# A change to a kernel

A Trainium2 kernel in raw Bass. Each change is traced through the code before it is run; then its result is given, and at the end why.

## The inputs

The reference program's inputs, by name, type and shape:

~~~text
L0_attn_hidden_states: float32 [32, 256, 128]
L0_attn_Wq: float32 [128, 128]
L0_attn_Wk: float32 [128, 128]
L0_attn_Wv: float32 [128, 128]
L0_attn_Wg: float32 [128, 128]
L0_attn_Wo: float32 [128, 128]
L0_attn_lepe_w: float32 [128, 1, 5]
L0_attn_lepe_b: float32 [128]
L0_ffn_W: float32 [128, 128]
L0_ffn_Wp: float32 [32, 128]
L0_ffn_bp: float32 [32]
L0_ffn_sim: float32 [32, 4]
L0_ffn_temp: float32 [1]
L0_ffn_Wd0: float32 [1, 128]
L0_ffn_Wu0: float32 [128, 1]
L0_ffn_Wd1: float32 [2, 128]
L0_ffn_Wu1: float32 [128, 2]
L0_ffn_Wd2: float32 [4, 128]
L0_ffn_Wu2: float32 [128, 4]
L0_ffn_Wd3: float32 [8, 128]
L0_ffn_Wu3: float32 [128, 8]
L1_attn_W: float32 [128, 384]
L1_attn_b: float32 [384]
L1_ffn_w_gate: float32 [16, 128]
L1_ffn_w1_e: float32 [16, 64, 128]
L1_ffn_w3_e: float32 [16, 64, 128]
L1_ffn_w2_e: float32 [16, 128, 64]
L1_ffn_w1_s: float32 [128, 128]
L1_ffn_w3_s: float32 [128, 128]
L1_ffn_w2_s: float32 [128, 128]
~~~

## The kernel

This version passes the check below. Parts that the changes do not touch are left out, as marked.

~~~python
from contextlib import ExitStack
import numpy as np
import concourse.bass as bass
from concourse import mybir
ALU = mybir.AluOpType
ACT = mybir.ActivationFunctionType
AX = mybir.AxisListType
F32 = mybir.dt.float32
F32R = mybir.dt.float32r
BF16 = mybir.dt.bfloat16
P = 128
SEQ = 256
TILES = 4
BLOCK = TILES * P
SEQS = BLOCK // SEQ
HEADS, HD = 8, 16
TAPS = 5
PROJ, RANKS = 32, (1, 2, 4, 8)
RANK_SUM, RANK_PAD = sum(RANKS), 16
SUB = 32
EXPERTS, GROUPS, EF = 16, 4, 64
CHUNKS = EXPERTS * EF // P
UNITS = P // EXPERTS
KV = P + HEADS
CVW = P + 1
LARGE = 3.0e38
LOGITS = PROJ + len(RANKS)
ALLCH = CHUNKS + 1
EPS = 1e-5
CLAMP_MAX = float(np.log(1.0 / 0.01))
# ... lines 31 to 33 left out
WEIGHT_COLS = {}
CONST_COLS = {}
def _place(table, parts):
    at = 0
# ... lines 38 to 41 left out
N_WEIGHT = _place(WEIGHT_COLS, [("w1", ALLCH * P), ("w3", ALLCH * P), ("qk", 2 * P), ("g", P), ("v", P), ("base", P),
                                ("proj", PROJ), ("logit", len(RANKS)), ("down", RANK_PAD), ("cq", P), ("ck", P),
                                ("cv", P), ("gate", EXPERTS)])
W_LATE, W_SPLIT = WEIGHT_COLS["w3"][1], WEIGHT_COLS["v"][1]
W_SMALL = WEIGHT_COLS["down"][1] - WEIGHT_COLS["proj"][0]
N_CONST = _place(CONST_COLS, [("w2", ALLCH * P), ("sel_exp", CHUNKS * P), ("ident", P), ("wo", P), ("cos", BLOCK),
# ... lines 48 to 53 left out
C_LATE = CONST_COLS["sel_exp"][1]
LATE_LOADS = 2 + EXPERTS
def n_is(n, least):
    return not isinstance(n, int) or n >= least
class Signal:
    def __init__(self, sem, per):
        self.sem, self.per = sem, per
    def at(self, n, k=None):
# ... lines 62 to 67 stand in the diff
    return not (isinstance(n, int) and n == 0)
def build(nc, x_dram, weight_dram, whole_dram, out_dram):
# ... lines 70 to 75 stand in the diff
    out_view = out_dram.rearrange("(n t p) d -> n p t d", t=TILES, p=P)
    with ExitStack() as ctx:
        def sb(name, shape, dt=F32):
            return ctx.enter_context(nc.sbuf_tensor(name, shape, dt))
        def sig(name, per=1):
            return Signal(ctx.enter_context(nc.semaphore(name)), per)
        bank = [ctx.enter_context(nc.psum_tensor(f"bank{i}", [P, BLOCK], F32)) for i in range(8)]
        GB, UB, CB, YB = bank[0:4]
        A0, A1 = bank[4:6]
        B0, B1 = bank[6:8]
        w_raw = sb("w_raw", [P, N_WEIGHT])
        w_hi = sb("w_hi", [P, W_SPLIT], F32R)
        w_lo = sb("w_lo", [P, W_SPLIT], F32R)
        whole = sb("whole", [P, N_CONST])
# ... lines 90 to 98 left out
        def routed(ap):
            return ap[:, 0:CHUNKS * P].rearrange("p (c e r) -> p c e r", e=EXPERTS, r=UNITS)
        def shared(name):
            a, b = WEIGHT_COLS[name]
            return w_raw[:, a + CHUNKS * P:b]
        def const(name, parts=P):
            a, b = CONST_COLS[name]
# ... lines 106 to 111 stand in the diff
        sim_sq = sb("sim_sq", [PROJ, 4])
        sim_n2 = sb("sim_n2", [PROJ, 4])
        sim_rn = sb("sim_rn", [PROJ, 4])
        sim_s = sb("sim_s", [PROJ, 4])
        b_logit = sb("b_logit", [P, LOGITS])
# ... lines 117 to 128 left out
        x3 = [sb(f"x3_{i}", [P, TILES, P]) for i in range(2)]
# ... lines 130 to 146 left out
        res = {k: sb(f"res{k}", [P, TILES, P]) for k in (0, 2, 3)}
        stats = [sb(f"stats{k}", [P, TILES, 6]) for k in range(4)]
# ... lines 149 to 152 left out
        x1, x2, x4 = (sb(name, [P, TILES, P]) for name in ("x1", "x2", "x4"))
# ... lines 154 to 170 left out
        down_x = sb("down_x", [P, TILES, 3, SUB])
        downT = sb("downT", [3 * SUB, BLOCK], F32R)
        up_x = sb("up_x", [3 * SUB, P], F32R)
# ... lines 174 to 208 left out
        comb = sb("comb", [P, TILES, P])
        silu = sb("silu", [P, 2, BLOCK])
        gu = sb("gu", [P, 2, BLOCK])
# ... lines 212 to 218 stand in the diff
        p_qk, p_v, p_g, p_kv = sig("p_qk", 2), sig("p_v"), sig("p_g"), sig("p_kv")
        p_qT, p_vT, p_num = sig("p_qT"), sig("p_vT"), sig("p_num", SEQS)
        p_aT, p_y = sig("p_aT"), sig("p_y")
        v_rope, g_qk, a_v, a_g = sig("v_rope", 6), sig("g_qk", 2), sig("a_v"), sig("a_g")
        v_kv, a_qT, a_vT, a_tap, v_conv = sig("v_kv"), sig("a_qT"), sig("a_vT", SEQS), sig("a_tap"), sig("v_conv", TAPS - 1)
        a_mean, a_cent = sig("a_mean"), sig("a_cent", SEQS)
        v_den, v_rden, v_att = sig("v_den", SEQS), sig("v_rden"), sig("v_att", SEQS)
        v_mix, g_oT = sig("v_mix", SEQS), sig("g_oT")
        v_res = {k: sig(f"v_res{k}", TILES if k == 2 else 1) for k in (0, 2, 3)}
        v_st = [sig(f"v_st{k}", TILES) for k in range(4)]
        g_ln = [sig(f"g_ln{k}", 10 if k == 0 else 11) for k in range(4)]
        v_x1, a_x2, a_x3 = sig("v_x1", TILES), sig("a_x2", TILES), sig("a_x3", TILES)
        a_x4 = sig("a_x4", TILES)
# ... lines 232 to 236 left out
        a_cq, v_cv, v_max, g_max, a_exp, a_pT, v_rinv = (sig("a_cq"), sig("v_cv", 2), sig("v_max", 4), sig("g_max", 4),
                                                         sig("a_exp", 4), sig("a_pT", 2), sig("v_rinv"))
        p_fold, a_fold, v_fold = sig("p_fold"), sig("a_fold"), sig("v_fold")
        R_MASKED, R_TOP = 13, 17
        p_gate, a_ez, v_r, p_cT = sig("p_gate"), sig("a_ez"), sig("v_r", 29), sig("p_cT")
        p_G, p_U, p_w2 = sig("p_G", ALLCH), sig("p_U", ALLCH), sig("p_w2", ALLCH)
        a_silu, v_gu, v_hid = sig("a_silu", ALLCH), sig("v_gu", ALLCH), sig("v_hid", CHUNKS)
# ... lines 244 to 252 stand in the diff
            nc.sync.dma_start(whole[:, a + CHUNKS * P:b], whole_dram[:, a + CHUNKS * P:b]).then_inc(late_in.sem, 16)
            for e in range(EXPERTS):
                rows, cols = e * EF % P, a + e * EF // P * P
                nc.sync.dma_start(whole[e * UNITS:(e + 1) * UNITS, a:a + CHUNKS * P].rearrange("p (c d) -> p c d", d=P),
                                  whole_dram[rows:rows + EF, cols:cols + P].rearrange("(c r) d -> r c d", r=UNITS)
                                  ).then_inc(late_in.sem, 16)
            def load_after(n, half):
                sp.wait_ge(v_res[0].sem, v_res[0].at(n))
                nc.sync.dma_start(x_in[:, half], x_view[n + 2]).then_inc(x_ld[half].sem, 16)
            def store(n):
                sp.wait_ge(a_x4.sem, a_x4.at(n))
                nc.sync.dma_start(out_view[n], x4[:]).then_inc(x_st.sem, 16)
# ... lines 265 to 270 left out
            sp.wait_ge(x_st.sem, x_st.at(blocks - 1))
        @block.tensor
        def _(pe):
            mm = nc.tensor.matmul
# ... lines 275 to 280 left out
            def transpose_tiles(out, src, eye, parts=P):
                for t in range(TILES):
                    last = nc.tensor.transpose(out[0:parts, t * P:(t + 1) * P], src(t), eye)
                return last
# ... lines 285 to 304 stand in the diff
                mm3(A1[:], hi("v"), lo("v"), x0T_hi[:], x0T_lo[:]).then_inc(p_vT.sem, 1)
            def a_qk(n):
                for h, b in ((0, A0), (1, A1)):
                    if h == 1:
                        pe.wait_ge(a_vT.sem, a_vT.at(n))
                    for i in range(2):
                        xh, xl = tile(x0T_hi, 2 * h + i), tile(x0T_lo, 2 * h + i)
                        out = b[:, i * 2 * P:(i + 1) * 2 * P]
                        mm(out, xh, hi("qk"), start=True, stop=False)
                        mm(out, xh, lo("qk"), start=False, stop=False)
                        last = mm(out, xl, hi("qk"), start=False, stop=True)
                    last.then_inc(p_qk.sem, 1)
            def a_g_(n):
# ... lines 318 to 323 stand in the diff
                    for i in range(2):
                        last = mm(A1[:, s * SEQ:s * SEQ + KV], qk[:, 2 * s + i, P:2 * P], v_one[:, 2 * s + i, :],
                           start=i == 0, stop=i == 1)
                last.then_inc(p_kv.sem, 1)
            def a_v_(n):
                pe.wait_ge(a_cent.sem, a_cent.at(n))
                pe.wait_ge(v_rope.sem, v_rope.at(n))
                transpose_tiles(A1, lambda t: tile(v_cent, t), ident).then_inc(p_v.sem, 1)
            def a_qT_(n):
                pe.wait_ge(a_g.sem, a_g.at(n))
                pe.wait_ge(g_qk.sem, g_qk.at(n))
                transpose_tiles(A0, lambda t: qk[:, t, 0:P], ident).then_inc(p_qT.sem, 1)
            def a_num_(n):
                pe.wait_ge(a_qT.sem, a_qT.at(n))
                pe.wait_ge(v_kv.sem, v_kv.at(n))
                for s, b in ((0, A0), (1, A1)):
                    for i in range(2):
                        last = mm(b[:, i * SEQ:i * SEQ + KV], tile(qT, 2 * s + i), kv_m[:, s, :], start=True, stop=True)
                    last.then_inc(p_num.sem, 1)
            def a_aT(n):
# ... lines 344 to 349 stand in the diff
                last.then_inc(p_y.sem, 1)
            def b_xT(n):
# ... lines 352 to 357 stand in the diff
                a, b = WEIGHT_COLS["proj"][0], WEIGHT_COLS["down"][1]
                w = b - a
                for t in range(TILES):
                    last = mm(B0[:, t * w:(t + 1) * w], tile(xT[1], t), w_raw[:, a:b], start=True, stop=True)
                last.then_inc(p_small.sem, 1)
            def b_dnT(n):
                pe.wait_ge(v_down.sem, v_down.at(n))
                transpose_tiles(B0, lambda t: down_x[:, t].rearrange("p a r -> p (a r)"), ident, parts=3 * SUB).then_inc(p_dnT.sem, 1)
            def b_up(n):
# ... lines 367 to 372 stand in the diff
                last.then_inc(p_up.sem, 1)
            def c_xT(n):
# ... lines 375 to 380 stand in the diff
                pe.wait_ge(v_fold.sem, 3)
                wqT, wkT = foldT[:, 0:P], foldT[:, P:2 * P]
                mm(B1[:, 0:P], wqT, wkT, start=True, stop=True)
                mm(B1[:, P:P + 1], wkT, const("bcq"), start=True, stop=True)
                mm(B1[:, P + 1:P + 2], wqT, const("bck"), start=True, stop=True)
                mm(B1[:, P + 2:P + 3], const("ones"), b_qk[:], start=True, stop=True).then_inc(p_fold.sem, 1)
            def c_project(n):
# ... lines 388 to 390 left out
                mm(B1[:], m_qk[:], xT[2][:], start=True, stop=True).then_inc(p_cq.sem, 1)
            def c_value(n, half):
# ... lines 393 to 396 left out
                for i in range(2):
                    last = mm(b[:, i * SEQ:i * SEQ + CVW], tile(xT[2], 2 * half + i), w_cv[:], start=True, stop=True)
# ... lines 399 to 407 left out
            def c_pT(n):
                for s, b in ((0, B0), (1, B1)):
                    pe.wait_ge(a_exp.sem, a_exp.at(n, 2 * s + 2))
                    for i in range(3):
                        last = nc.tensor.transpose(b[:, i * P:(i + 1) * P], prob[:, s, i * P:(i + 1) * P], ident)
                    last.then_inc(p_pT.sem, 1)
            def c_av(n):
                pe.wait_ge(a_pT.sem, a_pT.at(n))
                for s in range(SEQS):
                    mm(tile(B1, 2 * s), probT[:, s, 0:P], cv[:, 2 * s, 0:P], start=True, stop=True)
                    mm(tile(B1, 2 * s + 1), probT[:, s, P:2 * P], cv[:, 2 * s, 0:P], start=True, stop=False)
                    last = mm(tile(B1, 2 * s + 1), probT[:, s, 2 * P:3 * P], cv[:, 2 * s + 1, 0:P], start=False, stop=True)
                last.then_inc(p_av.sem, 1)
            def r_xT(n, odd):
                pe.wait_ge(a_x3.sem, a_x3.at(n))
                transpose_tiles(B1, lambda t: x3[odd][:, t], ident).then_inc(p_xT[3].sem, 1)
            def r_gate(n):
                pe.wait_ge(a_x3h.sem, a_x3h.at(n))
                for t in range(TILES):
                    last = mm(B1[:, t * EXPERTS:(t + 1) * EXPERTS], tile(xT[3], t), raw("gate"), start=True, stop=True)
                last.then_inc(p_gate.sem, 1)
            def d_cT(n):
# ... lines 430 to 432 left out
                transpose_tiles(CB, lambda t: comb[:, t], ident).then_inc(p_cT.sem, 1)
            def d_hidden(n, odd, c):
# ... lines 435 to 441 stand in the diff
                    pe.wait_ge(a_silu.sem, a_silu.at(n, c))
                w = c * P, (c + 1) * P
# ... lines 444 to 447 left out
            def d_down(n, c):
                if c < CHUNKS:
# ... lines 450 to 452 left out
                if c == 0 and started(n):
                    pe.wait_ge(v_res[3].sem, v_res[3].at(n - 1))
# ... lines 455 to 460 stand in the diff
                if a: a_xT_(i, odd, load)
                if d: d_hidden(i - 3, 1 - odd, 0)
                if c: c_scores(i - 2)
                if d: d_cT(i - 3)
                if a: a_vT_(i)
# ... lines 466 to 474 stand in the diff
                if d: d_hidden(i - 3, 1 - odd, 2)
                if a: a_kv(i)
                if d: d_hidden(i - 3, 1 - odd, 3)
                if d: d_down(i - 3, 1)
                if a: a_qT_(i)
                if d: d_hidden(i - 3, 1 - odd, 4)
# ... lines 481 to 495 left out
                if d: d_hidden(i - 3, 1 - odd, 8)
                if b: c_xT(i - 1)
                if d: d_down(i - 3, 7)
                if b: c_project(i - 1)
# ... lines 500 to 519 stand in the diff
                act.wait_ge(p_fold.sem, 2)
                fn(m_qk[:], B1[:, 0:P], ACT.Copy, scale=C_SCALE).then_inc(a_fold.sem, 1)
                fn(r_b[:], B1[:, P:P + 1], ACT.Copy, scale=C_SCALE).then_inc(a_fold.sem, 1)
                fn(w_cv[:, P:CVW], B1[:, P + 1:P + 2], ACT.Copy, scale=C_SCALE).then_inc(a_fold.sem, 1)
                fn(b_cv[:, P:CVW], B1[:, P + 2:P + 3], ACT.Copy, scale=C_SCALE).then_inc(a_fold.sem, 1)
            def split_late():
                act.wait_ge(late_in.sem, LATE_LOADS * 16)
                for name in ("w1", "w3"):
                    fn(routed(hi(name)), by_unit(name), ACT.Copy).then_inc(setup_a.sem, 1)
                    fn(hi(name, CHUNKS * P), shared(name), ACT.Copy).then_inc(setup_a.sem, 1)
            def copy_xT(n, k, b):
                act.wait_ge(p_xT[k].sem, p_xT[k].at(n))
                fn(xT[k][:], b[:], ACT.Copy).then_inc(a_xT[k].sem, 1)
# ... lines 533 to 544 left out
            def a_g_(n):
                act.wait_ge(p_g.sem, p_g.at(n))
                fn(gT[:], A0[:], ACT.Copy).then_inc(a_g.sem, 1)
            def a_qT_(n):
                act.wait_ge(p_qT.sem, p_qT.at(n))
                fn(qT[:], A0[:], ACT.Copy).then_inc(a_qT.sem, 1)
            def a_vT_(n):
                act.wait_ge(p_vT.sem, p_vT.at(n))
                for s in range(SEQS):
                    fn(vT[:, s, 2:2 + SEQ], A1[:, s * SEQ:(s + 1) * SEQ], ACT.Identity,
                       accum_out=v_sum[:, s:s + 1]).then_inc(a_vT.sem, 1)
                act.wait_ge(a_vT.sem, a_vT.at(n))
                fn(neg_mean[:], v_sum[:], ACT.Copy, scale=-1.0 / SEQ).then_inc(a_mean.sem, 1)
                act.wait_ge(a_mean.sem, a_mean.at(n))
                for s in range(SEQS):
# ... lines 560 to 565 stand in the diff
                act.wait_ge(v_b.sem, v_b.at(n, B_LOGITS))
                fn(lg_e[:], lg_s[:], ACT.Exp).then_inc(a_b.sem, 1)
            def b_small(n):
                act.wait_ge(p_small.sem, p_small.at(n))
                fn(small[:].rearrange("p t c -> p (t c)"), B0[:, 0:TILES * W_SMALL], ACT.Copy).then_inc(a_small.sem, 1)
            def b_dnT(n):
                act.wait_ge(p_dnT.sem, p_dnT.at(n))
                fn(downT[:], B0[0:3 * SUB, :], ACT.Copy).then_inc(a_dnT.sem, 1)
            def c_query(n):
# ... lines 575 to 577 left out
                fn(cqT[:], B1[:], ACT.Identity, bias=r_b[:]).then_inc(a_cq.sem, 1)
# ... lines 579 to 585 left out
            def c_pT(n):
                for s, b in ((0, B0), (1, B1)):
                    act.wait_ge(p_pT.sem, p_pT.at(n, s + 1))
                    fn(probT[:, s, :], b[:, 0:3 * P], ACT.Copy).then_inc(a_pT.sem, 1)
            def c_norm(n, odd):
                act.wait_ge(g_ln[2].sem, g_ln[2].at(n))
                for t in range(TILES):
# ... lines 593 to 598 stand in the diff
                for t in range(TILES):
                    fn(x4[:, t, :], res[3][:, t, :], ACT.Identity, scale=rstd[3][:, t:t + 1],
                       bias=shift[3][:, t:t + 1]).then_inc(a_x4.sem, 1)
            def r_hi(n, odd):
                act.wait_ge(p_xT[3].sem, p_xT[3].at(n))
                fn(xT[3][:], B1[:], ACT.Copy).then_inc(a_xT[3].sem, 1)
                fn(x3T_hi[odd][:], B1[:], ACT.Copy).then_inc(a_x3h.sem, 1)
            def r_exp(n):
                act.wait_ge(p_gate.sem, p_gate.at(n))
                fn(ez[:], B1[:, 0:TILES * EXPERTS], ACT.Exp, scale=-1.0).then_inc(a_ez.sem, 1)
            def d_silu(n, c):
                act.wait_ge(p_G.sem, p_G.at(n, c + 1))
                if c > 1 or started(n):
                    act.wait_ge(v_gu.sem, v_gu.at(n, max(c - 1, 0)))
                fn(silu[:, c % 2], GB[:], ACT.Silu).then_inc(a_silu.sem, 1)
# ... lines 614 to 619 stand in the diff
                if c: c_pT(i - 2)
# ... lines 621 to 626 stand in the diff
                if d: d_silu(i - 3, 2)
                if d: d_silu(i - 3, 3)
                if second(i): split_late()
                if c: c_norm(i - 2, odd)
# ... lines 631 to 644 left out
                if first_turn(i): fold_keys()
            for i in range(turns):
                turn(i, i % 2)
        @block.vector
# ... lines 649 to 686 stand in the diff
            def heads(ap):
                return ap.rearrange("p (h d) -> p h d", d=HD)
            def tiles(ap):
                return ap.rearrange("p (t d) -> p t d", t=TILES)
            def per_tile(ap, w=4):
                return ap.unsqueeze(2).broadcast_to([P, TILES, w])
            def all_tiles(ap, w=4):
# ... lines 694 to 699 stand in the diff
                    tt(rope_c[:, h], b[:], const("cos"), ALU.mult).then_inc(v_rope.sem, 1)
                    tt(out[:, :, 0:half], src[:, :, half:HD], sin[:, :, 0:half], ALU.mult).then_inc(v_rope.sem, 1)
                    tt(out[:, :, half:HD], src[:, :, 0:half], sin[:, :, half:HD], ALU.mult).then_inc(v_rope.sem, 1)
            def a_kv(n):
                dve.wait_ge(p_kv.sem, p_kv.at(n))
                kv = A1[:].rearrange("p (s c) -> p s c", s=SEQS)
                first, end = CONST_COLS["hmask"][0], CONST_COLS["hmask8"][1]
                mask = whole[:, first:end].unsqueeze(1).broadcast_to([P, SEQS, KV])
                tt(kv_m[:], kv[:, :, 0:KV], mask, ALU.mult).then_inc(v_kv.sem, 1)
# ... lines 709 to 722 left out
            def a_mix(n):
# ... lines 724 to 726 left out
                for s in range(SEQS):
                    stt(mixT[:, s * SEQ:(s + 1) * SEQ], A0[:, s * SEQ:(s + 1) * SEQ], neg_mean[:, s:s + 1], conv[:, s],
                        ALU.subtract, ALU.add).then_inc(v_mix.sem, 1)
            def norm_stats(k, n):
                dve.wait_ge(v_res[k].sem, v_res[k].at(n))
                for t in range(TILES):
                    nc.vector.bn_stats(stats[k][:, t, :], res[k][:, t, :]).then_inc(v_st[k].sem, 1)
            def a_layer_norm(n):
                dve.wait_ge(g_ln[0].sem, g_ln[0].at(n))
                for t in range(TILES):
                    ts(x1[:, t, :], res[0][:, t, :], mean[0][:, t:t + 1], rstd[0][:, t:t + 1],
                       ALU.subtract, ALU.mult).then_inc(v_x1.sem, 1)
            def a_res(n, half):
                dve.wait_ge(p_y.sem, p_y.at(n))
                tt(res[0][:], x_in[:, half], tiles(A1[:]), ALU.add).then_inc(v_res[0].sem, 1)
                norm_stats(0, n)
# ... lines 743 to 748 stand in the diff
                    bb(1)
                    tt(proj_sq[:], proj_b[:, :, 0:PROJ], proj_b[:, :, 0:PROJ], ALU.mult).then_inc(v_b.sem, 1)
                    bb(2)
                    red(proj_n2[:], proj_sq[:], AX.X, ALU.add).then_inc(v_b.sem, 1)
                    bb(3)
                    ts(proj_n2c[:], proj_n2[:], 1e-24, None, ALU.max).then_inc(v_b.sem, 1)
            def b_logits(n):
                bb = lambda k: dve.wait_ge(v_b.sem, v_b.at(n, k))
                dve.wait_ge(g_b.sem, g_b.at(n))
                tt(lg[:], proj_b[:, :, PROJ:LOGITS], per_tile(proj_rn[:]), ALU.mult).then_inc(v_b.sem, 1)
# ... lines 759 to 827 left out
                    stt(groups(g_tie[:]), groups(g_diff[:]), 0.0, all_tiles(const("before"), GROUPS * GROUPS),
                        ALU.is_equal, ALU.mult).then_inc(v_r.sem, 1)
# ... lines 830 to 864 left out
            def r_combine(n):
# ... lines 866 to 896 left out
                tt(comb[:].rearrange("p t (e r) -> p t e r", r=UNITS), wsel[:].unsqueeze(3).broadcast_to(each),
                   winv[:].unsqueeze(2).unsqueeze(3).broadcast_to(each), ALU.mult).then_inc(v_r.sem, 1)
            def d_gu(n, c):
                dve.wait_ge(a_silu.sem, a_silu.at(n, c + 1))
                dve.wait_ge(p_U.sem, p_U.at(n, c + 1))
                if c < CHUNKS:
                    tt(gu[:, c % 2], silu[:, c % 2], UB[:], ALU.mult).then_inc(v_gu.sem, 1)
                else:
                    dve.wait_ge(p_w2.sem, p_w2.at(n, c - 1))
                    tt(hid[:, c % 2], silu[:, c % 2], UB[:], ALU.mult).then_inc(v_gu.sem, 1)
            def d_hid(n, c):
                dve.wait_ge(v_gu.sem, v_gu.at(n, c + 1))
                dve.wait_ge(p_cT.sem, p_cT.at(n))
# ... lines 910 to 916 stand in the diff
                tt(res[3][:], x3[odd][:], tiles(YB[:]), ALU.add).then_inc(v_res[3].sem, 1)
                norm_stats(3, n)
            def turn(i, odd):
                a, b, c, d, e = live(i), live(i - 1), live(i - 2), live(i - 3), live(i - 4)
                if c: c_max(i - 2)
                if d: d_gu(i - 3, 0)
# ... lines 923 to 929 stand in the diff
                if d: d_hid(i - 3, 1)
                if a: conv_tap(i, 1)
# ... lines 932 to 966 left out
                if first_turn(i): fold_bias()
            for i in range(turns):
                turn(i, i % 2)
# ... lines 970 to 982 stand in the diff
                    tt(qk[:, 2 * h:2 * h + 2, :].rearrange("p t d -> p (t d)"), rope_c[:, h], rope_s[:, h],
                       ALU.add).then_inc(g_qk.sem, 1)
            def a_gate(n):
                pool.wait_ge(v_mix.sem, v_mix.at(n))
# ... lines 987 to 992 stand in the diff
                    tt(out, in0, in1, op).then_inc(g_ln[k].sem, 1)
                    count[0] += 1
                    if chained:
                        pool.wait_ge(g_ln[k].sem, g_ln[k].at(n, count[0]))
                put(m[:, 0], st[:, :, 1], st[:, :, 4], ALU.add, False)
                put(m[:, 1], st[:, :, 1], st[:, :, 4], ALU.subtract, False)
# ... lines 999 to 1016 left out
            def b_norm(n):
                pool.wait_ge(v_b.sem, v_b.at(n, B_NORM2))
                tt(proj_rn[:], proj_n2c[:], const("neg_half"), ALU.pow).then_inc(g_b.sem, 1)
            def x0_lo(n):
                pool.wait_ge(a_x0h.sem, a_x0h.at(n))
                pool.wait_ge(a_xT[0].sem, a_xT[0].at(n))
                tt(x0T_lo[:], xT[0][:], x0T_hi[:].bitcast(F32), ALU.subtract).then_inc(g_x0l.sem, 1)
            def x3_lo(n, odd):
                pool.wait_ge(a_xT[3].sem, a_xT[3].at(n))
                pool.wait_ge(a_x3h.sem, a_x3h.at(n))
                tt(x3T_lo[odd][:], xT[3][:], x3T_hi[odd][:].bitcast(F32), ALU.subtract).then_inc(g_x3l.sem, 1)
            def turn(i, odd):
                a, b, c, d, e = live(i), live(i - 1), live(i - 2), live(i - 3), live(i - 4)
# ... lines 1030 to 1035 stand in the diff
                if a: a_gate(i)
                if b: ln_of(1, i - 1)
                if c: x3_lo(i - 2, odd)
# ... lines 1039 to 1041 left out
def _constants():
# ... lines 1043 to 1057 left out
    c["before"] = np.tile((g[None, :] < g[:, None]).reshape(1, -1), (P, 1))
# ... lines 1059 to 1062 left out
    for name, value in (("zero", 0.0), ("half", 0.5), ("neg_half", -0.5), ("quarter", 0.25), ("inv_p", 1.0 / P),
                        ("eps", EPS)):
        lo, up = CONST_COLS[name]
        c[name] = np.full((P, up - lo), value)
    return c
def _fill(width, table, parts):
    out = np.zeros((P, width), np.float32)
    for name, a in parts.items():
        lo, up = table[name]
        out[:a.shape[0], lo:lo + a.shape[1]] = a
    return out
def kernel(**inputs):
# ... lines 1075 to 1083 left out
    up = np.zeros((3, SUB, P), np.float32)
    up[:, 0:RANK_SUM] = np.concatenate([ffn(f"Wu{i}").T for i in range(4)], axis=0)
    up = up.reshape(3 * SUB, P)
# ... lines 1087 to 1092 left out
    whole = _constants()
# ... lines 1094 to 1112 left out
~~~

## The check

Each version is built for the chip and then run in the instruction-level simulator with its race detector on. The run must end, and the outputs must be finite and agree with the reference within bounds. A version can fail by a data race, a semaphore race, a deadlock, NaN or inf, wrong values, a read of memory that it has not written, or a refusal by the build. The simulator fills memory that was never written with NaN and refuses most reads of bytes that still belong to an earlier tile.

## Change 1, to the kernel above

~~~diff
--- before.py
+++ after.py
@@ -62,6 +62,8 @@
         return n * self.per + (self.per if k is None else k)
 def second(i):
     return isinstance(i, int) and i == 1
+def early(i):
+    return isinstance(i, int) and i < 3
 def first_turn(i):
     return isinstance(i, int) and i == 0
 def started(n):
@@ -70,6 +72,8 @@
     blocks = x_dram.shape[0] // BLOCK
     turns = blocks + 4
     assert blocks % 2 == 0
+    def is_last(n):
+        return isinstance(n, int) and n == blocks - 1
     def live(n):
         return not isinstance(n, int) or 0 <= n < blocks
     x_view = x_dram.rearrange("(n t p) d -> n p t d", t=TILES, p=P)
@@ -106,6 +110,10 @@
             return whole[0:parts, a:b]
         ident = const("ident")
         mask = sb("mask", [P, 3 * P])
+        spare = sb("spare", [P, 3 * P])
+        early_exp = sb("early_exp", [P, 1])
+        last_mv, last_rstd = sb("last_mv", [P, TILES, 2]), sb("last_rstd", [P, TILES])
+        last_var = sb("last_var", [P, TILES])
         neg_s = sb("neg_s", [P, SEQS, 3 * P])
         clamp_t = sb("clamp_t", [P, 1])
         escale = sb("escale", [P, 1])
@@ -212,7 +220,11 @@
         hid = sb("hid", [P, 2, BLOCK])
         w_in, k_in, late_in, x_st = sig("w_in"), sig("k_in"), sig("late_in"), sig("x_st", 16)
         x_ld = [sig(f"x_ld{i}", 16) for i in range(2)]
-        setup_v, setup_a, setup_p, setup_g = sig("setup_v"), sig("setup_a"), sig("setup_p"), sig("setup_g")
+        setup_v, setup_a, setup_g = sig("setup_v"), sig("setup_a"), sig("setup_g")
+        p_sim, v_sim, a_sim, g_sim, id_in = sig("p_sim"), sig("v_sim"), sig("a_sim"), sig("g_sim"), sig("id_in")
+        V_SIM = 10
+        p_half, v_fin, v_last = sig("p_half"), sig("v_fin"), sig("v_last", TILES)
+        setup_w = sig("setup_w")
         p_xT = [sig(f"p_x{k}T") for k in range(4)]
         a_xT = [sig(f"a_x{k}T") for k in range(4)]
         a_x0h, g_x0l, a_x3h, g_x3l = sig("a_x0h"), sig("g_x0l"), sig("a_x3h"), sig("g_x3l")
@@ -244,9 +256,11 @@
         block = ctx.enter_context(nc.Block())
         @block.sync
         def _(sp):
-            nc.sync.dma_start(whole[:, C_LATE:], whole_dram[:, C_LATE:]).then_inc(k_in.sem, 16)
+            i, j = CONST_COLS["ident"]
+            nc.sync.dma_start(whole[:, i:j], whole_dram[:, i:j]).then_inc(id_in.sem, 16)
             nc.sync.dma_start(x_in[:, 0], x_view[0]).then_inc(x_ld[0].sem, 16)
             nc.sync.dma_start(w_raw[:, W_LATE:], weight_dram[:, W_LATE:]).then_inc(w_in.sem, 16)
+            nc.sync.dma_start(whole[:, j:], whole_dram[:, j:]).then_inc(k_in.sem, 16)
             nc.sync.dma_start(x_in[:, 1], x_view[1]).then_inc(x_ld[1].sem, 16)
             nc.sync.dma_start(w_raw[:, 0:W_LATE], weight_dram[:, 0:W_LATE]).then_inc(late_in.sem, 16)
             a, b = CONST_COLS["w2"]
@@ -285,20 +299,27 @@
             def raw(name, a=0, b=None):
                 first, end = WEIGHT_COLS[name]
                 return w_raw[:, first + a:(end if b is None else first + b)]
-            pe.wait_ge(k_in.sem, 16)
-            pe.wait_ge(setup_v.sem, 1)
-            mm(A0[0:PROJ, 0:4], const("ones", PROJ)[:, 0:PROJ], sim_sq[:], start=True, stop=True).then_inc(setup_p.sem, 1)
-            pe.wait_ge(setup_v.sem, 7)
-            mm(A1[:, 0:4], const("wp", PROJ), sim_s[:], start=True, stop=True)
-            mm(B0[:, 0:4], const("bprep", PROJ), sim_s[:], start=True, stop=True).then_inc(setup_p.sem, 1)
-            pe.wait_ge(setup_v.sem, 13)
-            pe.wait_ge(setup_a.sem, 3)
+            def warm():
+                mm(YB[:, 0:SEQ], spare[:, 0:P], spare[:, P:3 * P], start=True, stop=True)
+            pe.wait_ge(setup_w.sem, 1)
+            for _ in range(3):
+                warm()
+            pe.wait_ge(id_in.sem, 16)
+            def sim_norm():
+                pe.wait_ge(v_sim.sem, 1)
+                mm(B0[0:PROJ, 0:4], const("ones", PROJ)[:, 0:PROJ], sim_sq[:], start=True, stop=True).then_inc(p_sim.sem, 1)
+            def sim_project():
+                pe.wait_ge(v_sim.sem, 6)
+                mm(B1[:, 0:4], const("wp", PROJ), sim_s[:], start=True, stop=True)
+                mm(B1[:, 4:8], const("bprep", PROJ), sim_s[:], start=True, stop=True).then_inc(p_sim.sem, 1)
             def a_xT_(n, half, load):
                 pe.wait_ge(x_ld[half].sem, x_ld[half].at(load))
                 if started(n):
                     pe.wait_ge(v_mix.sem, v_mix.at(n - 1))
                 transpose_tiles(A0, lambda t: x_in[:, half, t], ident).then_inc(p_xT[0].sem, 1)
             def a_vT_(n):
+                if not started(n):
+                    pe.wait_ge(setup_v.sem, 1)
                 pe.wait_ge(g_x0l.sem, g_x0l.at(n))
                 if started(n):
                     pe.wait_ge(v_res[0].sem, v_res[0].at(n - 1))
@@ -318,6 +339,8 @@
                 pe.wait_ge(v_rope.sem, v_rope.at(n, 3))
                 mm3(A0[:], hi("g"), lo("g"), x0T_hi[:], x0T_lo[:]).then_inc(p_g.sem, 1)
             def a_kv(n):
+                if not started(n):
+                    pe.wait_ge(setup_g.sem, 4)
                 pe.wait_ge(g_qk.sem, g_qk.at(n))
                 pe.wait_ge(a_v.sem, a_v.at(n))
                 for s in range(SEQS):
@@ -344,6 +367,8 @@
                 pe.wait_ge(v_att.sem, v_att.at(n))
                 transpose_tiles(A0, lambda t: att[:, t], ident).then_inc(p_aT.sem, 1)
             def a_out(n):
+                if not started(n):
+                    pe.wait_ge(k_in.sem, 16)
                 pe.wait_ge(g_oT.sem, g_oT.at(n))
                 for t in range(TILES):
                     last = mm(tile(A1, t), tile(oT, t), const("wo"), start=True, stop=True)
@@ -352,6 +377,8 @@
                 pe.wait_ge(v_x1.sem, v_x1.at(n))
                 if started(n):
                     pe.wait_ge(a_pT.sem, a_pT.at(n - 1, 1))
+                else:
+                    pe.wait_ge(v_sim.sem, V_SIM)
                 transpose_tiles(B0, lambda t: x1[:, t], ident).then_inc(p_xT[1].sem, 1)
             def b_small(n):
                 pe.wait_ge(a_xT[1].sem, a_xT[1].at(n))
@@ -367,6 +394,8 @@
                 pe.wait_ge(a_dnT.sem, a_dnT.at(n))
                 if started(n):
                     pe.wait_ge(a_ez.sem, a_ez.at(n - 1))
+                else:
+                    pe.wait_ge(a_sim.sem, 2)
                 for t in range(TILES):
                     mm(tile(B1, t), tile(xT[1], t), raw("base"), start=True, stop=False)
                     last = mm(tile(B1, t), tile(downT, t), up_x[:], start=False, stop=True)
@@ -375,6 +404,8 @@
                 pe.wait_ge(a_x2.sem, a_x2.at(n))
                 transpose_tiles(B0, lambda t: x2[:, t], ident).then_inc(p_xT[2].sem, 1)
             def fold_keys():
+                pe.wait_ge(w_in.sem, 16)
+                pe.wait_ge(v_sim.sem, V_SIM)
                 nc.tensor.transpose(B0[:, 0:P], raw("cq"), ident)
                 nc.tensor.transpose(B0[:, P:2 * P], raw("ck"), ident).then_inc(p_fold.sem, 1)
                 pe.wait_ge(a_fold.sem, 1)
@@ -435,7 +466,7 @@
                 xh, xl = x3T_hi[odd], x3T_lo[odd]
                 if c == 0 and not started(n):
                     pe.wait_ge(late_in.sem, LATE_LOADS * 16)
-                    pe.wait_ge(setup_v.sem, 13 + 4)
+                    pe.wait_ge(setup_v.sem, 1 + 4)
                 if c == 0:
                     pe.wait_ge(g_x3l.sem, g_x3l.at(n))
                 if c > 0 or started(n):
@@ -455,6 +486,8 @@
                 a = CONST_COLS["w2"][0] + c * P
                 for t in range(TILES):
                     last = mm(tile(YB, t), tile(hid[:, c % 2], t), whole[:, a:a + P], start=c == 0 and t == 0, stop=c == CHUNKS and t == TILES - 1)
+                    if is_last(n) and c == CHUNKS and t == 1:
+                        last.then_inc(p_half.sem, 1)
                 last.then_inc(p_w2.sem, 1)
             def turn(i, odd, load=None):
                 a, b, c, d, e = live(i), live(i - 1), live(i - 2), live(i - 3), live(i - 4)
@@ -466,9 +499,11 @@
                 if d: d_hidden(i - 3, 1 - odd, 1)
                 if c: c_pT(i - 2)
                 if a: a_qk(i)
+                if first_turn(i): sim_norm()
                 if c: c_av(i - 2)
                 if b: b_xT(i - 1)
                 if a: a_g_(i)
+                if first_turn(i): sim_project()
                 if d: d_down(i - 3, 0)
                 if b: b_small(i - 1)
                 if a: a_v_(i)
@@ -500,20 +535,30 @@
                 if b: c_value(i - 1, 0)
                 if d: d_down(i - 3, 8)
                 if b: c_value(i - 1, 1)
+                if early(i): warm()
+                if early(i): warm()
+                if early(i): warm()
+                if early(i): warm()
+                if early(i): warm()
+                if early(i): warm()
+                if early(i): warm()
+                if early(i): warm()
+                if early(i): warm()
                 if first_turn(i): fold_keys()
             for i in range(turns):
                 turn(i, i % 2, i // 2)
         @block.scalar
         def _(act):
             fn = nc.scalar.activation
-            act.wait_ge(k_in.sem, 16)
-            act.wait_ge(setup_v.sem, 2)
-            fn(escale[:], clamp_t[:], ACT.Exp).then_inc(setup_a.sem, 1)
-            fn(up_x[:], const("up", 3 * SUB), ACT.Copy).then_inc(setup_a.sem, 1)
-            act.wait_ge(w_in.sem, 16)
-            fn(w_hi[:, W_LATE:], w_raw[:, W_LATE:W_SPLIT], ACT.Copy).then_inc(setup_a.sem, 1)
-            act.wait_ge(setup_a.sem, 3)
-            act.wait_ge(setup_v.sem, 13)
+            act.wait_ge(setup_w.sem, 1)
+            fn(early_exp[:], spare[:, 0:1], ACT.Exp)
+            def split_first():
+                act.wait_ge(w_in.sem, 16)
+                fn(w_hi[:, W_LATE:], w_raw[:, W_LATE:W_SPLIT], ACT.Copy).then_inc(setup_a.sem, 1)
+            def sim_exp():
+                act.wait_ge(v_sim.sem, 2)
+                fn(escale[:], clamp_t[:], ACT.Exp).then_inc(a_sim.sem, 1)
+                fn(up_x[:], const("up", 3 * SUB), ACT.Copy).then_inc(a_sim.sem, 1)
             def fold_keys():
                 act.wait_ge(p_fold.sem, 1)
                 fn(foldT[:], B0[:, 0:2 * P], ACT.Copy).then_inc(a_fold.sem, 1)
@@ -560,6 +605,9 @@
                     fn(v_cent[:, s * SEQ:(s + 1) * SEQ], vT[:, s, 2:2 + SEQ], ACT.Identity,
                        bias=neg_mean[:, s:s + 1]).then_inc(a_cent.sem, 1)
             def a_tap0(n):
+                if not started(n):
+                    act.wait_ge(k_in.sem, 16)
+                    act.wait_ge(setup_g.sem, 4)
                 fn(conv[:], vT[:, :, 0:SEQ], ACT.Identity, scale=const("taps")[:, 0:1],
                    bias=const("tapb")).then_inc(a_tap.sem, 1)
             def b_exp(n):
@@ -593,6 +641,8 @@
                     fn(x3[odd][:, t, :], res[2][:, t, :], ACT.Identity, scale=rstd[2][:, t:t + 1],
                        bias=shift[2][:, t:t + 1]).then_inc(a_x3.sem, 1)
             def e_norm(n):
+                if is_last(n):
+                    return
                 act.wait_ge(g_ln[3].sem, g_ln[3].at(n))
                 if started(n):
                     act.wait_ge(x_st.sem, x_st.at(n - 1))
@@ -614,6 +664,7 @@
             def turn(i, odd):
                 a, b, c, d, e = live(i), live(i - 1), live(i - 2), live(i - 3), live(i - 4)
                 if a: x0_hi(i)
+                if first_turn(i): split_first()
                 if d: d_silu(i - 3, 0)
                 if c: c_exp(i - 2)
                 if a: a_vT_(i)
@@ -621,6 +672,7 @@
                 if d: d_silu(i - 3, 1)
                 if b: copy_xT(i - 1, 1, B0)
                 if a: a_g_(i)
+                if first_turn(i): sim_exp()
                 if a: a_tap0(i)
                 if b: b_small(i - 1)
                 if a: a_v_(i)
@@ -649,38 +701,48 @@
         def _(dve):
             tt, ts, stt, red = (nc.vector.tensor_tensor, nc.vector.tensor_scalar, nc.vector.scalar_tensor_tensor,
                                 nc.vector.tensor_reduce)
-            dve.wait_ge(k_in.sem, 16)
+            nc.vector.memset(spare[:], 0.0).then_inc(setup_w.sem, 1)
+            nc.vector.memset(mask[:, P:2 * P], 0.0).then_inc(setup_w.sem, 1)
+            nc.vector.memset(down_x[:], 0.0).then_inc(setup_w.sem, 1)
             sim = const("sim", PROJ)
-            tt(sim_sq[:], sim, sim, ALU.mult).then_inc(setup_v.sem, 1)
-            ts(clamp_t[:], const("temp"), CLAMP_MAX, None, ALU.min).then_inc(setup_v.sem, 1)
-            nc.vector.memset(mask[:, P:2 * P], 0.0).then_inc(setup_v.sem, 1)
-            nc.vector.tensor_copy(mask[:].rearrange("p (a d) -> p a d", d=P)[:, 0:3:2], const("causal").unsqueeze(1).broadcast_to([P, 2, P])).then_inc(setup_v.sem, 1)
-            dve.wait_ge(setup_p.sem, 1)
-            ts(sim_n2[:], A0[0:PROJ, 0:4], 1e-24, None, ALU.max).then_inc(setup_v.sem, 1)
-            nc.vector.memset(down_x[:], 0.0).then_inc(setup_v.sem, 1)
-            dve.wait_ge(setup_g.sem, 2)
-            dve.wait_ge(setup_a.sem, 1)
-            stt(sim_s[:], sim, escale[0:PROJ, 0:1], sim_rn[:], ALU.mult, ALU.mult).then_inc(setup_v.sem, 1)
-            dve.wait_ge(w_in.sem, 16)
-            dve.wait_ge(setup_a.sem, 3)
-            tt(w_lo[:, W_LATE:], w_raw[:, W_LATE:W_SPLIT], w_hi[:, W_LATE:].bitcast(F32), ALU.subtract).then_inc(setup_v.sem, 1)
-            dve.wait_ge(setup_p.sem, 2)
-            a, b = WEIGHT_COLS["logit"]
-            nc.vector.tensor_copy(w_raw[:, a:b], A1[:, 0:4]).then_inc(setup_v.sem, 1)
-            nc.vector.tensor_copy(b_logit[:, PROJ:LOGITS], B0[:, 0:4]).then_inc(setup_v.sem, 1)
-            nc.vector.tensor_copy(b_logit[:, 0:PROJ], const("bp")).then_inc(setup_v.sem, 1)
-            tt(up_x[SUB:2 * SUB], const("up")[SUB:2 * SUB], up_x[SUB:2 * SUB].bitcast(F32), ALU.subtract).then_inc(setup_v.sem, 1)
-            a, b = WEIGHT_COLS["base"]
-            tt(w_raw[:, a:b], w_raw[:, a:b], ident, ALU.add).then_inc(setup_v.sem, 1)
-            dve.wait_ge(setup_g.sem, 2 + 3)
-            dve.wait_ge(setup_v.sem, 13)
+            def split_first():
+                dve.wait_ge(w_in.sem, 16)
+                dve.wait_ge(setup_a.sem, 1)
+                tt(w_lo[:, W_LATE:], w_raw[:, W_LATE:W_SPLIT], w_hi[:, W_LATE:].bitcast(F32), ALU.subtract).then_inc(setup_v.sem, 1)
+            def sim_square():
+                dve.wait_ge(k_in.sem, 16)
+                dve.wait_ge(setup_w.sem, 3)
+                tt(sim_sq[:], sim, sim, ALU.mult).then_inc(v_sim.sem, 1)
+                ts(clamp_t[:], const("temp"), CLAMP_MAX, None, ALU.min).then_inc(v_sim.sem, 1)
+                nc.vector.tensor_copy(mask[:].rearrange("p (a d) -> p a d", d=P)[:, 0:3:2], const("causal").unsqueeze(1).broadcast_to([P, 2, P])).then_inc(v_sim.sem, 1)
+                nc.vector.tensor_copy(b_logit[:, 0:PROJ], const("bp")).then_inc(v_sim.sem, 1)
+            def sim_clip():
+                dve.wait_ge(p_sim.sem, 1)
+                ts(sim_n2[:], B0[0:PROJ, 0:4], 1e-24, None, ALU.max).then_inc(v_sim.sem, 1)
+            def sim_scale():
+                dve.wait_ge(g_sim.sem, 1)
+                dve.wait_ge(a_sim.sem, 1)
+                stt(sim_s[:], sim, escale[0:PROJ, 0:1], sim_rn[:], ALU.mult, ALU.mult).then_inc(v_sim.sem, 1)
+            def sim_place():
+                dve.wait_ge(p_sim.sem, 2)
+                dve.wait_ge(w_in.sem, 16)
+                dve.wait_ge(a_sim.sem, 2)
+                a, b = WEIGHT_COLS["logit"]
+                nc.vector.tensor_copy(w_raw[:, a:b], B1[:, 0:4]).then_inc(v_sim.sem, 1)
+                nc.vector.tensor_copy(b_logit[:, PROJ:LOGITS], B1[:, 4:8]).then_inc(v_sim.sem, 1)
+                tt(up_x[SUB:2 * SUB], const("up")[SUB:2 * SUB], up_x[SUB:2 * SUB].bitcast(F32), ALU.subtract).then_inc(v_sim.sem, 1)
+                a, b = WEIGHT_COLS["base"]
+                tt(w_raw[:, a:b], w_raw[:, a:b], ident, ALU.add).then_inc(v_sim.sem, 1)
+                dve.wait_ge(v_sim.sem, V_SIM)
             def split_late():
                 dve.wait_ge(late_in.sem, LATE_LOADS * 16)
-                dve.wait_ge(setup_a.sem, 3 + 4)
+                dve.wait_ge(setup_a.sem, 1 + 4)
                 for name in ("w1", "w3"):
                     tt(routed(lo(name)), by_unit(name), routed(hi(name).bitcast(F32)), ALU.subtract).then_inc(setup_v.sem, 1)
                     tt(lo(name, CHUNKS * P), shared(name), hi(name, CHUNKS * P).bitcast(F32), ALU.subtract).then_inc(setup_v.sem, 1)
             def fold_bias():
+                dve.wait_ge(k_in.sem, 16)
+                dve.wait_ge(w_in.sem, 16)
                 tt(b_qk[:], const("bcq"), const("bck"), ALU.mult).then_inc(v_fold.sem, 1)
                 nc.vector.tensor_copy(w_cv[:, 0:P], w_raw[:, WEIGHT_COLS["cv"][0]:WEIGHT_COLS["cv"][1]]).then_inc(v_fold.sem, 1)
                 nc.vector.tensor_copy(b_cv[:, 0:P], const("bcv")).then_inc(v_fold.sem, 1)
@@ -694,6 +756,8 @@
                 return ap.unsqueeze(1).broadcast_to([P, TILES, w])
             def a_rope(n):
                 half = HD // 2
+                if not started(n):
+                    dve.wait_ge(k_in.sem, 16)
                 for h, b in ((0, A0), (1, A1)):
                     dve.wait_ge(p_qk.sem, p_qk.at(n, h + 1))
                     src, sin, out = heads(b[:]), heads(const("sin")), heads(rope_s[:, h])
@@ -743,6 +807,8 @@
             def b_norm(n, part):
                 bb = lambda k: dve.wait_ge(v_b.sem, v_b.at(n, k))
                 if part == 0:
+                    if not started(n):
+                        dve.wait_ge(v_sim.sem, V_SIM)
                     dve.wait_ge(a_small.sem, a_small.at(n))
                     tt(proj_b[:], small[:, :, 0:LOGITS], all_tiles(b_logit[:], LOGITS), ALU.add).then_inc(v_b.sem, 1)
                 if part == 1:
@@ -910,7 +976,31 @@
                 if c > 1 or started(n):
                     dve.wait_ge(p_w2.sem, p_w2.at(n, max(c - 1, 0)))
                 tt(hid[:, c % 2], gu[:, c % 2], CB[:], ALU.mult).then_inc(v_hid.sem, 1)
+            def d_last(n, odd):
+                dve.wait_ge(a_x4.sem, a_x4.at(n - 1))
+                for h in range(2):
+                    if h == 0:
+                        dve.wait_ge(p_half.sem, 1)
+                    else:
+                        dve.wait_ge(p_w2.sem, p_w2.at(n))
+                    tt(res[3][:, 2 * h:2 * h + 2], x3[odd][:, 2 * h:2 * h + 2], tiles(YB[:])[:, 2 * h:2 * h + 2], ALU.add).then_inc(v_last.sem, 1)
+                    dve.wait_ge(v_last.sem, h + 1)
+                    for t in range(2 * h, 2 * h + 2):
+                        nc.vector.bn_stats(stats[3][:, t, :], res[3][:, t, :]).then_inc(v_st[3].sem, 1)
+                dve.wait_ge(v_st[3].sem, v_st[3].at(n))
+                for t in range(TILES):
+                    nc.vector.bn_aggr(last_mv[:, t, :], stats[3][:, t, :]).then_inc(v_fin.sem, 1)
+                dve.wait_ge(v_fin.sem, TILES)
+                tt(last_var[:], last_mv[:, :, 1], const("eps"), ALU.add).then_inc(v_fin.sem, 1)
+                dve.wait_ge(g_ln[3].sem, g_ln[3].at(n - 1) + 1)
+                dve.wait_ge(x_st.sem, x_st.at(n - 1))
+                for t in range(TILES):
+                    ts(x4[:, t, :], res[3][:, t, :], last_mv[:, t, 0:1], last_rstd[:, t:t + 1],
+                       ALU.subtract, ALU.mult).then_inc(a_x4.sem, 1)
             def d_res(n, odd):
+                if is_last(n):
+                    d_last(n, odd)
+                    return
                 if started(n):
                     dve.wait_ge(a_x4.sem, a_x4.at(n - 1))
                 dve.wait_ge(p_w2.sem, p_w2.at(n))
@@ -923,7 +1013,12 @@
                 if d: d_hid(i - 3, 0)
                 if e: d_res(i - 4, odd)
                 if b: a_layer_norm(i - 1)
+                if first_turn(i): split_first()
                 if a: a_rope(i)
+                if first_turn(i): sim_square()
+                if first_turn(i): sim_clip()
+                if first_turn(i): sim_scale()
+                if first_turn(i): sim_place()
                 if c: c_res(i - 2)
                 if d: d_gu(i - 3, 1)
                 if b: b_norm(i - 1, 0)
@@ -970,13 +1065,13 @@
         @block.gpsimd
         def _(pool):
             tt = nc.gpsimd.tensor_tensor
-            pool.wait_ge(k_in.sem, 16)
             nc.gpsimd.memset(v_one[:, :, P:KV], 1.0).then_inc(setup_g.sem, 1)
-            pool.wait_ge(setup_v.sem, 5)
-            tt(sim_rn[:], sim_n2[:], const("neg_half", PROJ), ALU.pow).then_inc(setup_g.sem, 1)
             nc.gpsimd.memset(vT[:, :, 0:2], 0.0).then_inc(setup_g.sem, 1)
             nc.gpsimd.memset(vT[:, :, SEQ + 2:SEQ + 4], 0.0).then_inc(setup_g.sem, 1)
             nc.gpsimd.memset(conv[:], 0.0).then_inc(setup_g.sem, 1)
+            def sim_power():
+                pool.wait_ge(v_sim.sem, 5)
+                tt(sim_rn[:], sim_n2[:], const("neg_half", PROJ), ALU.pow).then_inc(g_sim.sem, 1)
             def a_rope(n):
                 for h in range(2):
                     pool.wait_ge(v_rope.sem, v_rope.at(n, 3 * h + 3))
@@ -987,6 +1082,12 @@
                 pool.wait_ge(a_g.sem, a_g.at(n))
                 tt(oT[:], mixT[:], gT[:], ALU.mult).then_inc(g_oT.sem, 1)
             def ln_of(k, n):
+                if k == 3 and is_last(n):
+                    pool.wait_ge(v_fin.sem, TILES + 1)
+                    tt(last_rstd[:], last_var[:], const("neg_half"), ALU.pow).then_inc(g_ln[3].sem, 1)
+                    return
+                if k == 0 and not started(n):
+                    pool.wait_ge(k_in.sem, 16)
                 pool.wait_ge(v_st[k].sem, v_st[k].at(n))
                 count, m, st = [0], moment[k], stats[k]
                 def put(out, in0, in1, op, chained=True):
@@ -1030,6 +1131,7 @@
                 if a: x0_lo(i)
                 if c: c_shift(i - 2)
                 if a: a_rope(i)
+                if first_turn(i): sim_power()
                 if c: ln_of(2, i - 2)
                 if b: b_norm(i - 1)
                 if e: ln_of(3, i - 4)
~~~

### Trace

1. Hunks in order.
 - Helpers `early(i)` (i < 3) and `is_last(n)` (n == blocks - 1).
 - New SBUF: `spare`, `early_exp`, `last_mv`, `last_rstd`, `last_var`.
 - Semaphores: `setup_p` goes; `p_sim`, `v_sim`, `a_sim`, `g_sim`, `id_in`, `p_half`, `v_fin`, `v_last`, `setup_w` come; `V_SIM = 10`.
 - SP: the constant load splits into `ident` (`id_in`) and the rest (`k_in`).
 - PE: `warm()` into YB; `sim_norm` into B0; `sim_project` into B1; first-trip waits in `a_vT_`, `a_kv`, `a_out`, `b_xT`, `b_up`, `fold_keys`; `d_hidden` waits 1 + 4; `d_down` adds `p_half` after t == 1 of the last chunk.
 - ACT: `early_exp`, `split_first`, `sim_exp`; waits in `a_tap0`; `e_norm` returns on the last block.
 - DVE: set-up is cut into functions in turn 0; `d_last` replaces `d_res` on the last block.
 - Pool: memsets first, `sim_power`, a short `ln_of(3)` on the last block, `k_in` in `ln_of(0)`.

2. Are all constants loaded before use? `C_LATE` is the end of `sel_exp`, so `ident` starts there and the two DMAs cover the old range. PE waits `id_in` 16 before any transpose. DVE's `tt(w_raw[:, a:b], w_raw[:, a:b], ident, ALU.add)` waits `p_sim` 2, posted by a matmul behind PE's `id_in` wait. DVE waits `k_in` in `a_rope(0)`; ACT in `a_tap0`, and `up` is read behind `v_sim` 2; Pool reads `neg_half` behind `v_sim` 5. PE's `ones`, `wp` and `bprep` stand behind `v_sim` 1 and 6, and `wo` behind `k_in`. Closed.

3. Counts of `v_sim`: `sim_square` gives 1 to 4, `sim_clip` 5, `sim_scale` 6, `sim_place` 7 to 10. Waits at 1, 2, 5, 6 and 10 match `sim_sq`, `clamp_t`, `sim_n2`, `sim_s` and the end. `a_sim` reaches 2, `g_sim` 1, `p_sim` 2. `setup_v` is 1 then 5; `setup_a` is 1 then 5; `setup_g` is 4. All agree with the new waits.

4. Can turn 0 deadlock? PE `a_vT_` needs `setup_v` 1: DVE `split_first` needs `setup_a` 1, which ACT gives after `x0_hi`, fed by `a_xT_`. PE `a_qk` feeds DVE `a_rope`, then `sim_square`. PE `sim_norm` follows and feeds `sim_clip`. Pool `sim_power` follows its `a_rope`, fed by `v_rope`. PE `a_g_` feeds ACT `a_g_`, then `sim_exp` gives `a_sim` 1. DVE `sim_scale` now has both inputs and posts 6, freeing `sim_project`. `sim_place` needs `p_sim` 2 and `a_sim` 2, both available. There is no cycle.

5. B0 and B1 in turn 0: does anything overwrite them too early? `fold_keys` waits `V_SIM` before writing B0 and then B1; `sim_clip` and both B1 copies are below that count. `b_xT(0)` also waits `V_SIM`, covering `w_raw` `logit`, `base` and `up_x`. `b_up(0)` waits `a_dnT`, which ACT posts after its `fold_keys` copies from B1, and ScalarE is strict FIFO. Closed.

6. Moved memsets. `mask`, `down_x`: DVE waits `setup_w` 3 in `sim_square`. `spare`: PE and ACT wait 1, and nothing rewrites it. `v_one` pads: PE waits `setup_g` 4 in `a_kv`. `vT` pads and `conv`: ACT waits 4 before `a_tap0` reads and overwrites them. The later `conv_tap` body is left out; the first reader that is printed is ordered. Closed.

7. Warm matmuls. `mm(YB[:, 0:SEQ], spare[:, 0:P], spare[:, P:3 * P])` is 128 by 256, legal in one bank. They run before turn 0 and at the ends of turns 0, 1 and 2. `d_down(0, 0)` runs in turn 3 with `start` at c == 0, t == 0. No DVE read of YB occurs before turn 4. `early_exp` is never read. Closed.

8. The last block's `x4` path, n = blocks - 1 (n = 1 for blocks = 2). `d_last` waits `a_x4.at(0)` = 4, so ACT's reads of `res[3]` and Pool's reads of `stats[3]` are finished. `v_last` is 1, 2. `v_st[3]` reaches 8 = `at(1)`. `v_fin` reaches 4, then 5 with `last_var`; Pool waits 5 and posts `g_ln[3]` 12 = `at(0) + 1`. DVE waits 12 and `x_st.at(0)`, then raises `a_x4` from 4 to 8. ACT returns in `e_norm`, so the two incrementing engines are ordered by the wait at 4. SP stores at 8. The width of `eps` is set in left-out lines. No fault is found here.

9. `p_half`. PE issues for c = 8: t = 0, t = 1 (`last.then_inc(p_half.sem, 1)`), t = 2, t = 3 (`p_w2`). Every output is `tile(YB, t)`. `YB` is one of `bank[0:4]`, shape `[P, BLOCK]` F32: 512 × 4 = 2048 bytes, exactly one bank. t = 2 and t = 3 write columns 256 to 511 on all 128 partitions.
 DVE, h = 0: `dve.wait_ge(p_half.sem, 1)`, then `tt(res[3][:, 0:2], x3[odd][:, 0:2], tiles(YB[:])[:, 0:2], ALU.add)` reads columns 0 to 255 on all partitions.
 Is anything else holding that read until t = 3 is complete? Its other wait is `a_x4.at(n - 1)`, from block n - 1. `p_w2.at(n)` stands only in the h == 1 branch. So PE's two writes and DVE's read are unordered in one bank.

10. Does the column split make that safe? The columns are disjoint, so the bytes do not overlap. But the Trainium skill's PSUM page states that a TensorE write and a VectorE access on one bank and quadrant collide even at disjoint columns, raise `PSUM_COLLISION`, and leave readers with wrong data. Here all four quadrants are shared.

11. Can timing keep them apart? In turn blocks + 3 only `e` is live, so DVE goes straight to `d_last`. Its preceding work produced the chunk-8 `hid` on which these matmuls depend. DVE is therefore likely to be parked at the `p_half` wait when t = 1 completes, while t = 2 and t = 3 follow at once on PE's queue. The read falls inside their writes. By contrast, the old `d_res` waited `p_w2.at(n)`, after the whole bank was written.

12. Could a different failure come first? The set-up paths of steps 2 to 7 closed, and step 8 shows finite, counted traffic. On hardware, reading a partial accumulation is allowed by that page when synchronised; here tiles 0 and 1 are final at `p_half`, so the bytes themselves are right.

13. Weighing: the single fault met is DVE's first-half read of YB against PE's writes of tiles 2 and 3, with no wait between them. A detector that works by bank should report it on the last block; one that looks only at bytes would let it by, which is the remaining doubt. The forecast is a data race of the PSUM bank conflict kind.

Verdict before the run: it fails with a data race (chance of passing: 21 in 100).

### Result

The version failed with a data race.

~~~text
PsumBankConflict: PSUM bank conflict (core 0): DVE READ(bank3) and the earlier PE WRITE(bank3) both use PSUM bank 3, partitions 0-31, and nothing orders them: the earlier instruction is PE instruction #3159 and engine DVE is only synchronized with PE instructions through #3157.
Prior Instruction I-4344 :  PE Matmult out=[dt.float32@bank3_set+384:[[512, 128], [1, 128]]] in=[dt.float32@whole_set+1024:[[4573, 128], [1, 128]], dt.float32@hid_set+384:[[1024, 128], [1, 128]]] start_tensor_calc=False stop_tensor_calc=True tile_size=(128, 128) tile_position=(0, 0)  update:S[p_w2]++1
Current Instruction I-9465 : DVE TensorTensor wait:S[p_half]>=1 out=[dt.float32@res3_set:[[512, 128], [1, 256]]] in=[dt.float32@x3_1_set:[[512, 128], [1, 256]], dt.float32@bank3_set:[[512, 128], [1, 256]]] op=AluOpType.add  update:S[v_last]++1
~~~

## Trying a fix

Step 9 found this fault: the `p_half` wait covers PE through #3157, while #3159 (`bank3_set+384`, tile 3, `p_w2`) still writes bank 3, `YB`. Here separate banks allow the early reading; on the last block, tiles 2 and 3 can accumulate in idle `A0`.

~~~diff
--- before.py
+++ after.py
@@ -486,5 +486,8 @@
                 a = CONST_COLS["w2"][0] + c * P
                 for t in range(TILES):
-                    last = mm(tile(YB, t), tile(hid[:, c % 2], t), whole[:, a:a + P], start=c == 0 and t == 0, stop=c == CHUNKS and t == TILES - 1)
+                    yb = A0 if is_last(n) and t > 1 else YB
+                    last = mm(tile(yb, t), tile(hid[:, c % 2], t), whole[:, a:a + P],
+                              start=c == 0 and (t == 0 or (is_last(n) and t == 2)),
+                              stop=c == CHUNKS and (t == TILES - 1 or (is_last(n) and t == 1)))
                     if is_last(n) and c == CHUNKS and t == 1:
                         last.then_inc(p_half.sem, 1)
@@ -984,5 +987,6 @@
                     else:
                         dve.wait_ge(p_w2.sem, p_w2.at(n))
-                    tt(res[3][:, 2 * h:2 * h + 2], x3[odd][:, 2 * h:2 * h + 2], tiles(YB[:])[:, 2 * h:2 * h + 2], ALU.add).then_inc(v_last.sem, 1)
+                    yb = (YB, A0)[h]
+                    tt(res[3][:, 2 * h:2 * h + 2], x3[odd][:, 2 * h:2 * h + 2], tiles(yb[:])[:, 2 * h:2 * h + 2], ALU.add).then_inc(v_last.sem, 1)
                     dve.wait_ge(v_last.sem, h + 1)
                     for t in range(2 * h, 2 * h + 2):
~~~

After `p_half` PE writes only `A0`, so DVE's first read has `YB` to itself; the second waits `p_w2`. Each bank starts its own accumulation at chunk 0, and no count changes. When `d_down` reaches the last block, stage a has no live block, and the chain through `g_oT` and `x3` orders `A0`'s earlier readers. A left-out late use of `A0`, or a second fault in `d_last`, is the remaining risk. Chance of passing: 86 in 100.

The patched version passed the check.

The run confirms that the bank conflict is gone with the `p_half` early read kept; the patched version was not run on a chip. It cures the fault: after the t = 1 matmul of chunk 8 PE writes only `A0`, so the first half's read shares no bank with those writes. No order is added; the last block occupies a second bank instead. The `start`, `stop` and bank edits passed together, so none is proven alone.

## Why change 1 failed

The rule that decides the case is the PSUM page's: accesses by two engines to one bank and quadrant must be ordered, and disjoint columns do not exempt them. Before the change, the one `p_w2.at(n)` wait in `d_res` stood ahead of the whole read.

A chip would be exposed too: the Trainium skill's PSUM page measures a TensorE write against a VectorE read of one bank and quadrant, disjoint columns included, as `PSUM_COLLISION`, with readers mostly getting wrong data. This kernel on a chip: not run.

The trace in hindsight. The forecast was right. Steps 9 and 10 decided it and hold. Recounted: `v_sim` 4 + 1 + 1 + 4 = 10; 512 × 4 = 2048 bytes; `v_st[3]` 8 and `g_ln[3]` 12 for blocks = 2. The result settles step 13's doubt: the detector does not go by bytes alone. The overlap in time in step 11 is likely, not shown by any run. Step 8 left the width of `eps` to unprinted lines, and step 6 the `conv_tap` body; the patched version leaves both untouched and passes. The trace named no second fault, and the run showed none.

To carry over. When a wait on a whole PSUM result is split so that another engine starts on the finished half, check whether the producer still writes the same bank and quadrant, because disjoint columns do not separate the engines.
